# A change to a kernel

A Trainium2 kernel in raw Bass. Each change is traced through the code before it is run; then its result is given, and at the end why.

## The inputs

From the reference program:

~~~python
kernel_name = 'mk_dlrm_tower_d1_rec_r8_c7aa76'
~~~

The reference program's inputs, by name, type and shape:

~~~text
dense_ctx: float32 [1024, 16]
ids: int32 [1024, 32]
tbl_0: float32 [1000, 32]
tbl_1: float32 [125000, 32]
tbl_2: float32 [125000, 32]
tbl_3: float32 [12500, 32]
tbl_4: float32 [1000, 32]
tbl_5: float32 [125000, 32]
tbl_6: float32 [125000, 32]
tbl_7: float32 [1250, 32]
tbl_8: float32 [125000, 32]
tbl_9: float32 [1000, 32]
tbl_10: float32 [125000, 32]
tbl_11: float32 [125000, 32]
tbl_12: float32 [1250, 32]
tbl_13: float32 [1000, 32]
tbl_14: float32 [12500, 32]
tbl_15: float32 [1000, 32]
tbl_16: float32 [1250, 32]
tbl_17: float32 [12500, 32]
tbl_18: float32 [1250, 32]
tbl_19: float32 [1250, 32]
tbl_20: float32 [1250, 32]
tbl_21: float32 [12500, 32]
tbl_22: float32 [1000, 32]
tbl_23: float32 [1250, 32]
tbl_24: float32 [1000, 32]
tbl_25: float32 [1000, 32]
tbl_26: float32 [1000, 32]
tbl_27: float32 [12500, 32]
tbl_28: float32 [1250, 32]
tbl_29: float32 [1250, 32]
tbl_30: float32 [1250, 32]
tbl_31: float32 [12500, 32]
W_top1: float32 [272, 512]
b_top1: float32 [512]
W_top2: float32 [512, 256]
b_top2: float32 [256]
W_top3: float32 [256, 1]
L0_rec_filter_0: float32 [1, 1024, 128]
L0_rec_filter_1: float32 [1, 4096, 128]
~~~

## The kernel

This version passes the check below. Parts that the changes do not touch are left out, as marked.

~~~python
import concourse.bass as bass
from concourse import mybir
from contextlib import ExitStack
BATCH, FIELDS, WIDTH, MAPS = 1024, 32, 32, 128
DENSE, HID1, HID2 = 16, 512, 256
P = 128
BATCH_TILES = BATCH // P
TILES = 4
GROUPS_OF_BT = WIDTH // TILES
GROUPS = BATCH_TILES * GROUPS_OF_BT
COLS = TILES * P
# ... lines 12 to 19 stand in the diff
RING = 4
OWNER = "XVSSVSVS"
# ... lines 22 to 39 stand in the diff
    return sum(OWNER[k % FILLS] in owners for k in range(end))
def positive(count):
    return not isinstance(count, int) or count > 0
def dlrm_tower(nc, dense, ids, tables, w_top1, b_top1, w_top2, b_top2, w_top3, filter0, filter1, out):
    fp32, fp32r, int32 = mybir.dt.float32, mybir.dt.float32r, mybir.dt.int32
    ALU, ACT, AX = mybir.AluOpType, mybir.ActivationFunctionType, mybir.AxisListType
    with ExitStack() as ctx:
        def sb(name, shape, dt=fp32):
            return ctx.enter_context(nc.sbuf_tensor(name, shape, dt))
        def pb(name, dt=fp32):
            return ctx.enter_context(nc.psum_tensor(name, [P, COLS], dt))
        def sem(name):
# ... lines 52 to 62 stand in the diff
        filter1_full = sb("filter1_full", [P, FIELDS * MAPS])
        filter1_high = sb("filter1_high", [P, FIELDS * MAPS], fp32r)
        filter1_low = sb("filter1_low", [P, FIELDS * MAPS], fp32r)
# ... lines 66 to 70 left out
        ids_all = sb("ids_all", [P, BATCH_TILES, FIELDS], int32)
        ids_now = sb("ids_now", [P, FIELDS], int32)
# ... lines 73 to 82 stand in the diff
        pooled0 = gathered[:, :, :].rearrange("p f d -> p (f d)")
        lanes = sb("lanes", [P, 2, UNIT_H, COLS])
# ... lines 85 to 92 stand in the diff
        fold3 = sb("fold3", [P, 256])
        fold4 = sb("fold4", [P, 2, COLS])
        total = sb("total", [P, COLS])
        pooled0_wide = sb("pooled0_wide", [P, BATCH_TILES * COLS])
        pooled1_wide = filter1_full
        pooled1 = sb("pooled1", [P, BATCH])
        dense_in = sb("dense_in", [P, BATCH_TILES, P])
        in_order = embedded[:, :, :].rearrange("p f c -> p (f c)")
        hidden1 = in_order[:, 0:HID1 // P * BATCH].rearrange("p (k b) -> p k b", b=BATCH)
        hidden2 = in_order[:, HID1 // P * BATCH:(HID1 + HID2) // P * BATCH].rearrange(
            "p (k b) -> p k b", b=BATCH)
        rest = in_order[:, (HID1 + HID2) // P * BATCH:]
# ... lines 105 to 112 stand in the diff
        top_loaded = sem("top_loaded")
        rows_gathered = sem("rows_gathered")
        embedded_ready = sem("embedded_ready")
# ... lines 116 to 137 stand in the diff
        block_contracted = sem("block_contracted")
        maps_high_ready = sem("maps_high_ready")
        maps_low_ready = sem("maps_low_ready")
        pooled0_added = sem("pooled0_added")
# ... lines 142 to 151 left out
        top_turned_copied = sem("top_turned_copied")
        hidden_summed = sem("hidden_summed")
# ... lines 154 to 164 stand in the diff
                              ap=[[(FIELDS + 1) * MAPS, count], [apart * MAPS, 2], [1, MAPS]])
                queue.dma_start(pair_both[first:first + count, block_, :, :], src).then_inc(filter0_loaded, 16)
            half = FIELDS // 2
            diagonal = bass.AP(tensor=filter0.tensor, offset=0, ap=[[(FIELDS + 1) * MAPS, FIELDS], [1, MAPS]])
            queue.dma_start(pair_both[0:FIELDS, 0, 0, :], diagonal).then_inc(filter0_loaded, 16)
            for s in range(1, half):
                at = s % DIST * FIELDS
                load(s // DIST, at, FIELDS - s, s, (FIELDS - 1) * s)
                i = FIELDS - s
                load(s // DIST, at + i, s, (FIELDS + 1) * i + FIELDS * (s - FIELDS), (FIELDS - 1) * (FIELDS - s))
            for copy in range(4):
                load(FULL, copy * half, half, half, (FIELDS - 1) * half)
# ... lines 177 to 182 stand in the diff
            sp.dma_start(ids_all[:, :, :], ids.rearrange("(t p) f -> p t f", p=P)).then_inc(ids_loaded, 16)
            sp.dma_start(filter1_full[:, :].rearrange("m (h n) -> m h n", h=FIELDS),
                         filter1.rearrange("o (h m) n -> m (o h) n", m=MAPS)).then_inc(filter1_loaded, 16)
            sp.wait_ge(blanks_ready, 2)
            load_pairs(sp)
            sp.wait_ge(blanks_ready, 4)
            for k in range(2):
                sp.dma_start(top1[:, k, :], w_top1[k * P:(k + 1) * P, :]).then_inc(top_loaded, 16)
            sp.dma_start(top1[0:DENSE, 2, :], w_top1[2 * P:2 * P + DENSE, :]).then_inc(top_loaded, 16)
            sp.dma_start(top2[:, :, :], w_top2.rearrange("(k p) n -> p k n", p=P)).then_inc(top_loaded, 16)
            sp.dma_start(top3[:, :], w_top3.rearrange("(k p) n -> p (k n)", p=P),
                         allow_slow_non_contiguous=True).then_inc(top_loaded, 16)
            sp.dma_start(bias1[:, :], b_top1.rearrange("(k p) -> p k", p=P),
                         allow_slow_non_contiguous=True).then_inc(top_loaded, 16)
            sp.dma_start(bias2[:, :], b_top2.rearrange("(k p) -> p k", p=P),
# ... lines 198 to 207 stand in the diff
        @block.gpsimd
        def _(pool):
            nc.gpsimd.memset(identity[:, :], 1.0).then_inc(identity_blank, 1)
            pool.wait_ge(identity_blank, 1)
            nc.gpsimd.affine_select(out=identity[:, :], in_=identity[:, :], compare_op=ALU.is_equal,
                                    fill=0.0, base=0, pattern=[[-1, P]],
                                    channel_multiplier=1).then_inc(identity_ready, 1)
            def next_ids(bt):
                pool.wait_ge(ids_ready, bt) if positive(bt) else None
                nc.gpsimd.tensor_copy(ids_now[:, :], ids_all[:, bass.ds(bt, 1), :].rearrange(
                    "p t f -> p (t f)")).then_inc(ids_ready, 1)
                pool.wait_ge(ids_ready, bt + 1)
            def gather(f, landing):
                pool.indirect_dma_start(landing[:, f, 0:WIDTH], None, tables[f][:, :],
                                        bass.IndirectOffsetOnAxis(ap=ids_now[:, f:f + 1], axis=0)
                                        ).then_inc(rows_gathered, 16)
            def fold_tile(group, j, par):
                tile = group * TILES + j
                pool.wait_ge(bank_scaled, group * (TILES * ACT_BANKS) + (j + 1) * ACT_BANKS)
                if positive(tile):
                    pool.wait_ge(folded, tile * 4)
                nc.gpsimd.tensor_tensor(fold1[:, :], scaled[:, j % 2, 0:1024], scaled[:, j % 2, 1024:2048],
                                        ALU.add).then_inc(folded, 1)
                pool.wait_ge(folded, tile * 4 + 1)
                nc.gpsimd.tensor_tensor(fold2[:, :], fold1[:, 0:512], fold1[:, 512:1024],
                                        ALU.add).then_inc(folded, 1)
                pool.wait_ge(folded, tile * 4 + 2)
                nc.gpsimd.tensor_tensor(fold3[:, :], fold2[:, 0:256], fold2[:, 256:512],
                                        ALU.add).then_inc(folded, 1)
                pool.wait_ge(folded, tile * 4 + 3)
                if positive(group - 1):
                    pool.wait_ge(total_ready, group - 1)
                nc.gpsimd.tensor_tensor(fold4[:, par, j * MAPS:(j + 1) * MAPS], fold3[:, 0:MAPS],
                                        fold3[:, MAPS:2 * MAPS], ALU.add).then_inc(folded, 1)
            def batch_tile(bt, more):
                if more:
                    pool.wait_ge(rows_gathered, (bt + 1) * (16 * FIELDS))
                    if positive(bt):
                        pool.wait_ge(embedded_ready, bt * 16)
                    next_ids(bt + 1)
                for g in range(GROUPS_OF_BT):
                    for j in range(TILES):
                        fold_tile(bt * GROUPS_OF_BT + g, j, g % 2)
                        n = g * TILES + j
                        for f in range(3 * n // 2, 3 * (n + 1) // 2):
                            if more and f < FIELDS:
                                gather(f, gathered)
            pool.wait_ge(ids_loaded, 16)
            next_ids(0)
            for f in range(FIELDS):
                gather(f, embedded)
            batch_tile(0, True)
            with pool.Fori(1, BATCH_TILES - 1) as bt:
                batch_tile(bt, True)
# ... lines 262 to 279 stand in the diff
                if positive(G // GROUPS_OF_BT):
                    act.wait_ge(embedded_ready, G // GROUPS_OF_BT * 16)
                if positive(G - 1):
                    act.wait_ge(unit_added, (G - 1) * (TILES * DVE_UNITS))
# ... lines 284 to 319 stand in the diff
                    j, b = k // FILLS, k % FILLS
                    if OWNER[b] == "V":
                        continue
                    if b == 0 and positive(G * TILES + (j - 1)):
                        act.wait_ge(folded, G * (TILES * 4) + ((j - 2) * 4 + 1))
# ... lines 325 to 332 stand in the diff
                        if OWNER[b] == "X":
                            dst = extra[:, j % 2, c * MAPS:(c + 1) * MAPS]
                        else:
                            at = OWNER[:b].count("S") * COLS + c * MAPS
                            dst = scaled[:, j % 2, at:at + MAPS]
                        last = nc.scalar.activation(dst, inner[k % RING][:, c * MAPS:(c + 1) * MAPS],
                                                    ACT.Copy, scale=fields[:, par, j, h:h + 1])
                    last.then_inc(bank_scaled, 1)
                    if more1 and k == FIELDS_AFTER:
                        take_fields(G + 1, 1 - par)
                    if more1 and k == LAST_HIGH_AFTER:
# ... lines 344 to 366 stand in the diff
                group(pair * 2, 0, True, True)
                group(pair * 2 + 1, 1, True, True)
# ... lines 369 to 371 left out
            for n, (half, layer, o) in enumerate(mlp_steps):
                act.wait_ge(hidden_summed, n + 1)
                dst, bias = (hidden1, bias1) if layer == 1 else (hidden2, bias2)
                nc.scalar.activation(dst[:, o, half * 512:(half + 1) * 512], inner[n % RING][:, :],
                                     ACT.Relu, bias=bias[:, o:o + 1]).then_inc(hidden_ready, 1)
            for half in range(2):
                act.wait_ge(y_summed, half + 1)
                nc.scalar.activation(y_row[0:1, half * 512:(half + 1) * 512], turned[half][0:1, :],
                                     ACT.Copy).then_inc(y_ready, 1)
        @block.vector
# ... lines 382 to 398 stand in the diff
                                    ALU.add).then_inc(last_filter_steps, 1)
            nc.vector.memset(dense_in[:, :, :], 0.0).then_inc(blanks_ready, 1)
            nc.vector.memset(top1[:, 2, :], 0.0).then_inc(blanks_ready, 1)
            nc.vector.memset(last_pairs[2 * FIELDS:P, :].bitcast(fp32), 0.0).then_inc(last_filter_steps, 1)
            nc.vector.memset(pooled0_wide[:, :], 0.0).then_inc(pooled0_added, 1)
            dve.wait_ge(high_ready, 1)
            nc.vector.tensor_tensor(filter1_low[:, :], filter1_full[:, :],
                                    filter1_high[:, :].bitcast(fp32), ALU.subtract).then_inc(low_ready, 1)
# ... lines 407 to 417 stand in the diff
                                    ALU.mult).then_inc(last_filter_steps, 1)
            dve.wait_ge(last_filter_steps, 5)
# ... lines 420 to 455 stand in the diff
                nc.vector.tensor_tensor(lanes_half[:, :].rearrange("p (a n) -> p a n", a=2),
                                        lanes[:, par, 0:2, :], lanes[:, par, 2:4, :],
                                        ALU.add).then_inc(lanes_halved, 1)
            def sum_lanes(G):
                dve.wait_ge(lanes_halved, G + 1)
                nc.vector.tensor_tensor(lanes_sum[:, :], lanes_half[:, 0:COLS], lanes_half[:, COLS:2 * COLS],
                                        ALU.add).then_inc(lanes_summed, 1)
            def sum_total(G, par):
                dve.wait_ge(lanes_summed, G + 1)
                dve.wait_ge(folded, (G + 1) * (TILES * 4))
                nc.vector.tensor_tensor(total[:, :], lanes_sum[:, :], fold4[:, par, :],
                                        ALU.add).then_inc(total_ready, 1)
            def pool_total(G):
                dve.wait_ge(total_ready, G + 1)
                dve.wait_ge(pooled1_added, G + 1)
                acc = pooled1_wide[:, bass.ds(G // GROUPS_OF_BT * COLS, COLS)]
                nc.vector.scalar_tensor_tensor(out=acc, in0=total[:, :], scalar=0.0, in1=acc,
                                               op0=ALU.max, op1=ALU.add).then_inc(pooled1_added, 1)
            def group(G, par, more1, more2, folds=(), fold=None):
                folds = list(folds)
                for k in range(SLOTS):
# ... lines 477 to 479 left out
                    n_before = OWNER[:b].count("V") * UNIT_H
                    if n_before == 0:
                        dve.wait_ge(bank_scaled, G * (TILES * ACT_BANKS) + (j * ACT_BANKS + 1))
                        if positive(G - 1):
                            dve.wait_ge(lanes_halved, G - 1)
                    dve.wait_ge(inner_ready, G * SLOTS + (k + 1))
                    for c in range(UNIT_H):
                        h = b * UNIT_H + c
                        acc = lanes[:, par, c, j * MAPS:(j + 1) * MAPS]
                        before = extra[:, j % 2, c * MAPS:(c + 1) * MAPS] if n_before == 0 else acc
                        if n_before:
                            dve.wait_ge(unit_added, G * (TILES * DVE_UNITS)
                                        + (j * DVE_UNITS + n_before + c - UNIT_H + 1))
                        nc.vector.scalar_tensor_tensor(out=acc, in0=inner[k % RING][:, c * MAPS:(c + 1) * MAPS],
                                                       scalar=fields[:, par, j, h:h + 1], in1=before,
                                                       op0=ALU.mult, op1=ALU.add).then_inc(unit_added, 1)
                    if folds and k not in (LANES_AFTER, LANES_SUM_AFTER, TOTAL_AFTER, POOL_TOTAL_AFTER):
                        wide, narrow, bt = folds.pop(0)
                        fold(wide, narrow, bt, bt + 1)
                    if positive(G) and k == LANES_AFTER:
                        halve_lanes(G - 1, 1 - par)
                    if positive(G) and k == LANES_SUM_AFTER:
                        sum_lanes(G - 1)
                    if positive(G) and k == TOTAL_AFTER:
                        sum_total(G - 1, 1 - par)
                    if positive(G) and k == POOL_TOTAL_AFTER:
# ... lines 506 to 528 stand in the diff
            with dve.Fori(1, GROUPS // 2 - 1) as pair:
                group(pair * 2, 0, True, True)
                group(pair * 2 + 1, 1, True, True)
            def fold_pooled(wide, narrow, first, end):
                v = wide[:, first * COLS:end * COLS].rearrange("p (t j n) -> p t n j", j=TILES, n=P)
                nc.vector.tensor_reduce(narrow[:, first * P:end * P].rearrange("p (t n) -> p t n", n=P), v,
                                        AX.X, ALU.add).then_inc(pooled_folded, 1)
            def copy_turned(half):
                for src, dst in ((0, pooled1_t), (1, dense_t)):
                    dve.wait_ge(top_turned, half * 2 + src + 1)
                    nc.vector.tensor_copy(dst[:, half * 512:(half + 1) * 512],
                                          turned[src][:, :]).then_inc(top_turned_copied, 1)
            group(GROUPS - 2, 0, True, False)
            dve.wait_ge(pooled0_added, GROUPS + 1)
            half_tiles = BATCH_TILES // 2
            group(GROUPS - 1, 1, False, False,
                  [(wide, narrow, bt) for wide, narrow in ((pooled0_wide, pooled0), (pooled1_wide, pooled1))
                   for bt in range(half_tiles)], fold_pooled)
# ... lines 547 to 553 left out
            dve.wait_ge(pooled1_added, GROUPS + 1)
            fold_pooled(pooled1_wide, pooled1, BATCH_TILES - 1, BATCH_TILES)
# ... lines 556 to 613 stand in the diff
                                       + slots_of("V", k - RING + 1) * UNIT_H)
                        else:
                            pe.wait_ge(bank_scaled, G * (TILES * ACT_BANKS) + slots_of("SX", k - RING + 1))
                    high = maps_high[:, par, j * P:(j + 1) * P]
                    low = maps_low[:, par, j * P:(j + 1) * P]
                    cols = slice(b * COLS, (b + 1) * COLS)
                    y = inner[k % RING]
                    nc.tensor.matmul(y[:, :], low, filter1_high[:, cols], start=True, stop=False)
                    nc.tensor.matmul(y[:, :], high, filter1_low[:, cols], start=False, stop=False)
# ... lines 623 to 644 stand in the diff
                group(pair * 2, 0, True, True)
# ... lines 646 to 649 left out
            pe.wait_ge(unit_added, GROUPS * TILES * DVE_UNITS)
            pe.wait_ge(bank_scaled, GROUPS * TILES * ACT_BANKS)
            for half in range(2):
                pe.wait_ge(pooled_folded, 8 + 3 * half)
                if half:
                    pe.wait_ge(top_turned_copied, 2)
                for src in range(2):
                    for j in range(TILES):
                        bt = half * TILES + j
                        a = pooled1[:, bt * P:(bt + 1) * P] if src == 0 else dense_in[:, bt, :]
                        last = nc.tensor.transpose(turned[src][:, j * P:(j + 1) * P], a, identity[:, :])
                    last.then_inc(top_turned, 1)
                pe.wait_ge(top_turned_copied, 2 * (half + 1))
                cols = slice(half * 512, (half + 1) * 512)
                for n, (of_half, layer, o) in enumerate(mlp_steps):
                    if of_half != half:
# ... lines 666 to 674 left out
                    for k, (w, x) in enumerate(terms):
                        last = nc.tensor.matmul(inner[n % RING][:, :], w, x, start=(k == 0),
                                                stop=(k == len(terms) - 1))
                    last.then_inc(hidden_summed, 1)
            for half in range(2):
                pe.wait_ge(hidden_ready, len(mlp_steps) // 2 * (half + 1))
                for k in range(HID2 // P):
                    last = nc.tensor.matmul(turned[half][0:1, :], top3[:, k:k + 1],
                                            hidden2[:, k, half * 512:(half + 1) * 512],
                                            start=(k == 0), stop=(k == HID2 // P - 1))
                last.then_inc(y_summed, 1)
_INS = (["dense_ctx", "ids"] + [f"tbl_{f}" for f in range(FIELDS)]
        + ["W_top1", "b_top1", "W_top2", "b_top2", "W_top3", "L0_rec_filter_0", "L0_rec_filter_1"])
def kernel(**inputs):
# ... lines 689 to 694 left out
    for name in _INS:
        a = _np.ascontiguousarray(inputs[name])
        arrays[f"in_{name}"] = a
        ap[name] = nc.dram_tensor(f"in_{name}", a.shape, _mybir.dt.from_np(a.dtype), kind="ExternalInput").ap()
    out = nc.dram_tensor("out_y", (BATCH, 1), _mybir.dt.float32, kind="ExternalOutput").ap()
# ... lines 700 to 704 left out
~~~

## The check

Each version is built for the chip and then run in the instruction-level simulator with its race detector on. The run must end, and the outputs must be finite and agree with the reference within bounds. A version can fail by a data race, a semaphore race, a deadlock, NaN or inf, wrong values, a read of memory that it has not written, or a refusal by the build. The simulator fills memory that was never written with NaN and refuses most reads of bytes that still belong to an earlier tile.

## Change 1, to the kernel above

~~~diff
--- before.py
+++ after.py
@@ -12,8 +12,7 @@
 DIST = P // FIELDS
 BLOCKS = 5
 FULL = BLOCKS - 1
-WRAP = 52
-PAIR = 2
+SPLIT_BLOCKS = 2
 UNIT_H = COLS // MAPS
 FILLS = FIELDS // UNIT_H
 SLOTS = TILES * FILLS
@@ -22,18 +21,15 @@
 DVE_UNITS = OWNER.count("V") * UNIT_H
 ACT_BANKS = FILLS - OWNER.count("V")
 FOLD_BANKS = OWNER.count("S")
-PARTS_BANK, SPREAD_BANK = 2, {-1: 0, 0: 1, 1: 2, 2: 0, 3: 2, 4: 1}
-CONTRACT_AT = [3, 7, 12, 17, 24]
-SHIFT_AT = [28, 0, 3, 8, 13]
-TURN_AT, REPEAT_AT = 20, 26
-FIELDS_AFTER, LAST_HIGH_AFTER, MAPS_AFTER = 5, 19, 24
-HIGH_AFTER, PARTS_AFTER, REPEATED_AFTER = 11, 21, 27
+CONTRACT_AT = [5, 9, 14, 19, 25]
+TURN_AT = 10
+BLOCK_HIGH_AFTER = [0, 5]
+FIELDS_AFTER, LAST_HIGH_AFTER, MAPS_AFTER = 7, 21, 26
+EARLY_AFTER, TURNED_AFTER = 8, 13
 PAIRS_AFTER = [30, 1, 6, 12, 17]
-LAST_LOW_AFTER, SPLIT_AFTER, POOL_MAPS_AFTER, LOW_AFTER = 20, 25, 28, 14
-LANES_AFTER, LANES_SUM_AFTER, TOTAL_AFTER, POOL_TOTAL_AFTER = 4, 9, 14, 22
-VOCAB = [1000, 125000, 125000, 12500, 1000, 125000, 125000, 1250, 125000, 1000, 125000, 125000,
-         1250, 1000, 12500, 1000, 1250, 12500, 1250, 1250, 1250, 12500, 1000, 1250, 1000, 1000,
-         1000, 12500, 1250, 1250, 1250, 12500]
+BLOCK_LOW_AFTER = [1, 6]
+LAST_LOW_AFTER, SPLIT_AFTER, POOL_MAPS_AFTER = 22, 28, 30
+LANES_AFTER, LANES_SUM_AFTER, TOTAL_AFTER, POOL_TOTAL_AFTER = 4, 9, 14, 20
 def slots_of(owners, end):
     if end < 0:
         return slots_of(owners, end + SLOTS) - slots_of(owners, SLOTS)
@@ -52,11 +48,10 @@
             return ctx.enter_context(nc.semaphore(name))
         identity = sb("identity", [P, P])
         field_match = sb("field_match", [P, FIELDS])
-        match_wrapped = sb("match_wrapped", [P, PAIR, WRAP])
-        spread = sb("spread", [P, PAIR, 1 + BLOCKS, P], fp32r)
-        pair_filter = sb("pair_filter", [P, BLOCKS, MAPS])
+        pair_filter = sb("pair_filter", [P, FULL - SPLIT_BLOCKS, MAPS])
+        split_high = sb("split_high", [P, SPLIT_BLOCKS, MAPS], fp32r)
+        split_low = sb("split_low", [P, SPLIT_BLOCKS, MAPS], fp32r)
         last_high = sb("last_high", [P, MAPS], fp32r)
-        last_low = sb("last_low", [P, MAPS])
         last_filter = sb("last_filter", [P, MAPS], fp32r)
         takes_high = sb("takes_high", [P, 1])
         takes_low = sb("takes_low", [P, 1])
@@ -73,10 +68,12 @@
         gathered = sb("gathered", [P, FIELDS, WIDTH])
         embedded = sb("embedded", [P, FIELDS, BATCH_TILES * WIDTH])
         fields = sb("fields", [P, 2, TILES, FIELDS])
-        parts = sb("parts", [P, PAIR, PAIR, 2, FIELDS], fp32r)
-        parts_t = sb("parts_t", [P, PAIR * P], fp32r)
+        early = sb("early", [P, FIELDS, TILES])
+        early_t = sb("early_t", [P, P])
         repeated = sb("repeated", [P, COLS])
-        pairs = sb("pairs", [P, 2, COLS])
+        pairs = sb("pairs", [P, BLOCKS, COLS])
+        block_high = sb("block_high", [P, COLS], fp32r)
+        block_low = sb("block_low", [P, COLS], fp32r)
         last_pairs = sb("last_pairs", [P, COLS], fp32r)
         maps_high = sb("maps_high", [P, 2, COLS], fp32r)
         maps_low = sb("maps_low", [P, 2, COLS], fp32r)
@@ -85,8 +82,10 @@
         lanes_half = sb("lanes_half", [P, 2 * COLS])
         lanes_sum = sb("lanes_sum", [P, COLS])
         scaled = sb("scaled", [P, 2, FOLD_BANKS * COLS])
-        pair_both = scaled[:, :, :].rearrange("p j c -> p (j c)")[:, 0:BLOCKS * 2 * MAPS].rearrange(
-            "p (t a n) -> p t a n", t=BLOCKS, a=2)
+        setup = scaled[:, :, :].rearrange("p j c -> p (j c)")
+        pair_both = setup[:, 0:BLOCKS * 2 * MAPS].rearrange("p (t a n) -> p t a n", t=BLOCKS, a=2)
+        pair_sum = setup[:, BLOCKS * 2 * MAPS:BLOCKS * 3 * MAPS].rearrange("p (t n) -> p t n", t=BLOCKS)
+        last_low = setup[:, BLOCKS * 3 * MAPS:(BLOCKS * 3 + 1) * MAPS]
         extra = sb("extra", [P, 2, COLS])
         fold1 = sb("fold1", [P, 1024])
         fold2 = sb("fold2", [P, 512])
@@ -105,8 +104,8 @@
         pooled1_t, dense_t = rest[:, 0:BATCH], rest[:, BATCH:2 * BATCH]
         y_row = pooled1[0:1, :]
         inner = [pb(f"inner{i}") for i in range(RING)]
-        turned = [pb(f"turned{i}") for i in range(3)]
-        maps_sum = pb("maps_sum")
+        turned = [pb(f"turned{i}") for i in range(2)]
+        maps_sum = [pb(f"maps_sum{i}") for i in range(2)]
         ids_loaded = sem("ids_loaded")
         filter0_loaded = sem("filter0_loaded")
         filter1_loaded = sem("filter1_loaded")
@@ -116,22 +115,22 @@
         stored = sem("stored")
         identity_blank = sem("identity_blank")
         identity_ready = sem("identity_ready")
-        match_blank = sem("match_blank")
+        match_ready = sem("match_ready")
         blanks_ready = sem("blanks_ready")
         pair_filter_ready = sem("pair_filter_ready")
         high_ready = sem("high_ready")
         low_ready = sem("low_ready")
         ids_ready = sem("ids_ready")
-        match_ready = sem("match_ready")
-        spread_ready = sem("spread_ready")
         fields_ready = sem("fields_ready")
-        high_parts_ready = sem("high_parts_ready")
-        low_parts_ready = sem("low_parts_ready")
-        parts_turned = sem("parts_turned")
-        parts_ready = sem("parts_ready")
-        turned_ready = sem("turned_ready")
-        repeated_ready = sem("repeated_ready")
+        early_ready = sem("early_ready")
+        fields_turned = sem("fields_turned")
+        turned_copied = sem("turned_copied")
+        turned_stored = sem("turned_stored")
+        repeated_loaded = sem("repeated_loaded")
+        moved_loaded = [sem(f"moved_loaded{t}") for t in range(BLOCKS)]
         pairs_ready = sem("pairs_ready")
+        block_high_ready = sem("block_high_ready")
+        block_low_ready = sem("block_low_ready")
         last_high_ready = sem("last_high_ready")
         last_low_ready = sem("last_low_ready")
         last_filter_steps = sem("last_filter_steps")
@@ -154,11 +153,6 @@
         hidden_ready = sem("hidden_ready")
         y_summed = sem("y_summed")
         y_ready = sem("y_ready")
-        def distances(which, first, step):
-            a = match_wrapped[:, which, first:first + FIELDS]
-            return bass.AP(tensor=a.tensor, offset=a.offset, ap=[a.ap[0], [step, DIST], [1, FIELDS]])
-        def parts_by_tile(part):
-            return parts[:, :, :, part, :].rearrange("p m q f -> p q m f")
         def load_pairs(queue):
             def load(block_, first, count, row, apart):
                 src = bass.AP(tensor=filter0.tensor, offset=row * MAPS,
@@ -177,6 +171,7 @@
         PAIR_LOADS = 1 + 2 * (FIELDS // 2 - 1) + 4
         mlp_steps = [(half, layer, o) for half in range(2) for layer, outs in ((1, HID1), (2, HID2))
                      for o in range(outs // P)]
+        spare = nc.dram_tensor("spare", (2, 2 * FIELDS, COLS), fp32, kind="Internal").ap()
         block = ctx.enter_context(nc.Block())
         @block.sync
         def _(sp):
@@ -198,10 +193,39 @@
                          allow_slow_non_contiguous=True).then_inc(top_loaded, 16)
             sp.dma_start(dense_in[:, :, 0:DENSE],
                          dense.rearrange("(t p) f -> p t f", p=P)).then_inc(top_loaded, 16)
+            def spread_group(G, par):
+                base = spare[par, 0, 0:1]
+                def rows(first, step, count):
+                    return bass.AP(tensor=base.tensor, offset=base.offset + first * COLS,
+                                   ap=[[step * COLS, count], [COLS, FIELDS], [1, COLS]])
+                def write(copy):
+                    sp.dma_start(spare[par, copy * FIELDS:(copy + 1) * FIELDS, :].rearrange(
+                        "f (j s) -> (f j) s", s=P), early_t[:, :]).then_inc(turned_stored, 16)
+                sp.wait_ge(turned_copied, G + 1)
+                write(0)
+                if positive(G):
+                    sp.wait_ge(block_contracted, (G - 1) * BLOCKS + 1)
+                write(1)
+                sp.wait_ge(turned_stored, (G + 1) * 32)
+                for t in range(FULL):
+                    if t and positive(G):
+                        sp.wait_ge(block_contracted, (G - 1) * BLOCKS + (t + 1))
+                    sp.dma_start(pairs[:, t, :], rows(DIST * t, 1, DIST)).then_inc(moved_loaded[t], 16)
+                if positive(G):
+                    sp.wait_ge(pairs_ready, G * BLOCKS)
+                sp.dma_start(repeated[:, :], rows(0, 0, DIST)).then_inc(repeated_loaded, 16)
+                if positive(G):
+                    sp.wait_ge(last_low_ready, G)
+                sp.dma_start(pairs[0:2 * FIELDS, FULL, :], rows(DIST * FULL, 0, 2)).then_inc(moved_loaded[FULL], 16)
+            def batch_tile(bt, more):
+                for g in range(GROUPS_OF_BT):
+                    spread_group(bt * GROUPS_OF_BT + g, g % 2)
+            batch_tile(0, True)
             with sp.Fori(1, BATCH_TILES) as bt:
                 sp.wait_ge(rows_gathered, (bt + 1) * (16 * FIELDS))
                 sp.dma_start(embedded[:, :, bass.ds(bt * WIDTH, WIDTH)],
                              gathered[:, :, :]).then_inc(embedded_ready, 16)
+                batch_tile(bt, True)
             sp.wait_ge(y_ready, 2)
             sp.dma_start(out.rearrange("b o -> o b"), y_row[0:1, :]).then_inc(stored, 16)
             sp.wait_ge(stored, 16)
@@ -262,18 +286,12 @@
             batch_tile(BATCH_TILES - 1, False)
         @block.scalar
         def _(act):
-            act.wait_ge(match_ready, 4)
-            for which in range(PAIR):
-                nc.scalar.activation(spread[:, which, 0, :].rearrange("p (s f) -> p s f", s=DIST),
-                                     distances(which, 0, 0), ACT.Copy)
-                for t in range(BLOCKS):
-                    last = nc.scalar.activation(spread[:, which, 1 + t, :].rearrange("p (s f) -> p s f", s=DIST),
-                                                distances(which, DIST * t, 1 if t < FULL else 0), ACT.Copy)
-            last.then_inc(spread_ready, 1)
             act.wait_ge(filter1_loaded, 16)
             nc.scalar.activation(filter1_high[:, :], filter1_full[:, :], ACT.Copy).then_inc(high_ready, 1)
             act.wait_ge(pair_filter_ready, 1)
-            nc.scalar.activation(last_high[:, :], pair_filter[:, FULL, :], ACT.Copy).then_inc(high_ready, 1)
+            nc.scalar.activation(split_high[:, :, :], pair_sum[:, 0:SPLIT_BLOCKS, :],
+                                 ACT.Copy).then_inc(high_ready, 1)
+            nc.scalar.activation(last_high[:, :], pair_sum[:, FULL, :], ACT.Copy).then_inc(high_ready, 1)
             def rows_of(G):
                 return embedded[:, :, bass.ds(G * TILES, TILES)].rearrange("p f j -> p j f")
             def fields_can_be_taken(G):
@@ -284,36 +302,36 @@
                     act.wait_ge(bank_scaled, (G - 1) * (TILES * ACT_BANKS))
             def take_fields(G, par):
                 nc.scalar.activation(fields[:, par, :, :], rows_of(G), ACT.Copy).then_inc(fields_ready, 1)
-            def high_can_be_taken(G):
+            def early_can_be_taken(G):
                 if positive(G // GROUPS_OF_BT):
                     act.wait_ge(embedded_ready, G // GROUPS_OF_BT * 16)
                 if positive(G):
-                    act.wait_ge(parts_turned, G)
-            def take_high(G):
-                src = rows_of(G).rearrange("p (q m) f -> p q m f", m=PAIR)
-                nc.scalar.activation(parts_by_tile(0), src, ACT.Copy).then_inc(high_parts_ready, 1)
+                    act.wait_ge(fields_turned, G)
+            def take_early(G):
+                nc.scalar.activation(early[:, :, :], embedded[:, :, bass.ds(G * TILES, TILES)],
+                                     ACT.Copy).then_inc(early_ready, 1)
+            def take_block_high(G, t):
+                act.wait_ge(pairs_ready, G * BLOCKS + (t + 1))
+                if positive(G * BLOCKS + t):
+                    used = G * BLOCKS + t if t else (G - 1) * BLOCKS + SPLIT_BLOCKS
+                    act.wait_ge(block_contracted, used)
+                nc.scalar.activation(block_high[:, :], pairs[:, t, :], ACT.Copy).then_inc(block_high_ready, 1)
             def take_last_high(G):
                 act.wait_ge(pairs_ready, (G + 1) * BLOCKS)
                 if positive(G):
                     act.wait_ge(block_contracted, G * BLOCKS)
-                nc.scalar.activation(last_pairs[0:2 * FIELDS, :], pairs[0:2 * FIELDS, FULL % 2, :],
+                nc.scalar.activation(last_pairs[0:2 * FIELDS, :], pairs[0:2 * FIELDS, FULL, :],
                                      ACT.Copy).then_inc(last_high_ready, 1)
-            def take_parts(G):
-                act.wait_ge(parts_turned, G + 1)
+            def take_turned(G):
+                act.wait_ge(fields_turned, G + 1)
                 if positive(G):
-                    act.wait_ge(turned_ready, G * (BLOCKS + 1))
-                nc.scalar.activation(parts_t[:, :], turned[PARTS_BANK][:, 0:PAIR * P],
-                                     ACT.Copy).then_inc(parts_ready, 1)
-            def take_repeated(G):
-                act.wait_ge(turned_ready, G * (BLOCKS + 1) + 1)
-                if positive(G):
-                    act.wait_ge(pairs_ready, G * BLOCKS)
-                nc.scalar.activation(repeated[:, :], turned[SPREAD_BANK[-1]][:, :], ACT.Copy).then_inc(repeated_ready, 1)
+                    act.wait_ge(turned_stored, G * 32)
+                nc.scalar.activation(early_t[:, :], turned[0][:, 0:P], ACT.Copy).then_inc(turned_copied, 1)
             def take_maps(G, par):
                 act.wait_ge(block_contracted, (G + 1) * BLOCKS)
                 if positive(G - 1):
                     act.wait_ge(inner_ready, (G - 1) * SLOTS)
-                nc.scalar.activation(maps_high[:, par, :], maps_sum[:, :],
+                nc.scalar.activation(maps_high[:, par, :], maps_sum[par][:, :],
                                      ACT.Relu).then_inc(maps_high_ready, 1)
             def group(G, par, more1, more2):
                 for k in range(SLOTS):
@@ -325,8 +343,8 @@
                         act.wait_ge(unit_added, G * (TILES * DVE_UNITS) + ((j - 2) * DVE_UNITS + UNIT_H))
                     if more1 and k == FIELDS_AFTER:
                         fields_can_be_taken(G + 1)
-                    if more2 and k == HIGH_AFTER:
-                        high_can_be_taken(G + 2)
+                    if more2 and k == EARLY_AFTER:
+                        early_can_be_taken(G + 2)
                     act.wait_ge(inner_ready, G * SLOTS + (k + 1))
                     for c in range(UNIT_H):
                         h = b * UNIT_H + c
@@ -344,23 +362,23 @@
                         take_last_high(G + 1)
                     if more1 and k == MAPS_AFTER:
                         take_maps(G + 1, 1 - par)
-                    if more2 and k == HIGH_AFTER:
-                        take_high(G + 2)
-                    if more2 and k == PARTS_AFTER:
-                        take_parts(G + 2)
-                    if more2 and k == REPEATED_AFTER:
-                        take_repeated(G + 2)
+                    if more1 and k in BLOCK_HIGH_AFTER:
+                        take_block_high(G + 1, BLOCK_HIGH_AFTER.index(k))
+                    if more2 and k == EARLY_AFTER:
+                        take_early(G + 2)
+                    if more2 and k == TURNED_AFTER:
+                        take_turned(G + 2)
             act.wait_ge(rows_gathered, 16 * FIELDS)
-            take_high(0)
+            take_early(0)
             take_fields(0, 0)
-            take_parts(0)
-            high_can_be_taken(1)
-            take_high(1)
-            take_repeated(0)
+            take_turned(0)
+            early_can_be_taken(1)
+            take_early(1)
+            take_turned(1)
+            for t in range(SPLIT_BLOCKS):
+                take_block_high(0, t)
             take_last_high(0)
             take_maps(0, 0)
-            take_parts(1)
-            take_repeated(1)
             group(0, 0, True, True)
             group(1, 1, True, True)
             with act.Fori(1, GROUPS // 2 - 1) as pair:
@@ -382,17 +400,10 @@
         def _(dve):
             nc.vector.memset(pair_both[:, 0, 1, :], 0.0).then_inc(blanks_ready, 1)
             nc.vector.memset(pair_both[:, FULL, :, :], 0.0).then_inc(blanks_ready, 1)
-            nc.vector.memset(match_wrapped[:, :, :], 0.0).then_inc(match_blank, 1)
             dve.wait_ge(identity_ready, 1)
             nc.vector.tensor_reduce(field_match[:, :], identity[:, :].rearrange("p (q f) -> p f q", f=FIELDS),
-                                    AX.X, ALU.add).then_inc(match_blank, 1)
-            dve.wait_ge(match_blank, 2)
-            for which in range(PAIR):
-                rows = slice(which * P // 2, (which + 1) * P // 2)
-                nc.vector.tensor_copy(match_wrapped[rows, which, 0:FIELDS],
-                                      field_match[rows, :]).then_inc(match_ready, 1)
-                nc.vector.tensor_copy(match_wrapped[rows, which, FIELDS:WRAP],
-                                      field_match[rows, 0:WRAP - FIELDS]).then_inc(match_ready, 1)
+                                    AX.X, ALU.add).then_inc(match_ready, 1)
+            dve.wait_ge(match_ready, 1)
             nc.vector.tensor_reduce(takes_high[:, :], field_match[:, 0:FIELDS // 2], AX.X,
                                     ALU.add).then_inc(last_filter_steps, 1)
             nc.vector.tensor_reduce(takes_low[:, :], field_match[:, FIELDS // 2:FIELDS], AX.X,
@@ -407,11 +418,18 @@
             dve.wait_ge(low_ready, 1)
             nc.vector.memset(pooled1_wide[:, :], 0.0).then_inc(pooled1_added, 1)
             dve.wait_ge(filter0_loaded, 16 * PAIR_LOADS)
-            nc.vector.tensor_tensor(pair_filter[:, :, :], pair_both[:, :, 0, :], pair_both[:, :, 1, :],
+            nc.vector.tensor_tensor(pair_sum[:, :, :], pair_both[:, :, 0, :], pair_both[:, :, 1, :],
                                     ALU.add).then_inc(pair_filter_ready, 1)
+            if SPLIT_BLOCKS < FULL:
+                kept = pair_both[:, SPLIT_BLOCKS:FULL, :, :]
+                nc.vector.tensor_tensor(pair_filter[:, :, :], kept[:, :, 0, :], kept[:, :, 1, :],
+                                        ALU.add).then_inc(pair_filter_ready, 1)
             dve.wait_ge(high_ready, 2)
             dve.wait_ge(pair_filter_ready, 1)
-            nc.vector.tensor_tensor(last_low[:, :], pair_filter[:, FULL, :], last_high[:, :].bitcast(fp32),
+            nc.vector.tensor_tensor(split_low[:, :, :], pair_sum[:, 0:SPLIT_BLOCKS, :],
+                                    split_high[:, :, :].bitcast(fp32), ALU.subtract).then_inc(low_ready, 1)
+            dve.wait_ge(high_ready, 3)
+            nc.vector.tensor_tensor(last_low[:, :], pair_sum[:, FULL, :], last_high[:, :].bitcast(fp32),
                                     ALU.subtract).then_inc(last_filter_steps, 1)
             dve.wait_ge(last_filter_steps, 4)
             nc.vector.tensor_scalar(last_low[:, :], last_low[:, :], takes_low[:, 0:1], None,
@@ -420,36 +438,34 @@
             nc.vector.scalar_tensor_tensor(out=last_filter[:, :], in0=last_high[:, :].bitcast(fp32),
                                            scalar=takes_high[:, 0:1], in1=last_low[:, :],
                                            op0=ALU.mult, op1=ALU.add).then_inc(last_filter_steps, 1)
-            def low_parts(G):
-                dve.wait_ge(high_parts_ready, G + 1)
-                full = embedded[:, :, bass.ds(G * TILES, TILES)].rearrange(
-                    "p f (q m) -> p q m f", m=PAIR)
-                nc.vector.tensor_tensor(parts_by_tile(1), full, parts_by_tile(0).bitcast(fp32),
-                                        ALU.subtract).then_inc(low_parts_ready, 1)
             def make_pairs(G, t):
-                dve.wait_ge(turned_ready, G * (BLOCKS + 1) + (t + 2))
-                if t == 0:
-                    dve.wait_ge(repeated_ready, G + 1)
-                used = max(t - 1, 0)
-                if positive(G * BLOCKS + used):
-                    dve.wait_ge(block_contracted, G * BLOCKS + used)
-                nc.vector.tensor_tensor(pairs[:, t % 2, :], turned[SPREAD_BANK[t]][:, :], repeated[:, :],
+                rows = slice(0, P if t < FULL else 2 * FIELDS)
+                dve.wait_ge(repeated_loaded, (G + 1) * 16)
+                dve.wait_ge(moved_loaded[t], (G + 1) * 16)
+                nc.vector.tensor_tensor(pairs[rows, t, :], pairs[rows, t, :], repeated[rows, :],
                                         ALU.mult).then_inc(pairs_ready, 1)
+            def take_block_low(G, t):
+                dve.wait_ge(block_high_ready, G * SPLIT_BLOCKS + (t + 1))
+                if positive(G * BLOCKS + t):
+                    used = G * BLOCKS + t if t else (G - 1) * BLOCKS + SPLIT_BLOCKS
+                    dve.wait_ge(block_contracted, used)
+                nc.vector.tensor_tensor(block_low[:, :], pairs[:, t, :], block_high[:, :].bitcast(fp32),
+                                        ALU.subtract).then_inc(block_low_ready, 1)
             def take_last_low(G):
                 dve.wait_ge(last_high_ready, G + 1)
                 rows = slice(FIELDS, 2 * FIELDS)
-                nc.vector.tensor_tensor(last_pairs[rows, :], pairs[rows, FULL % 2, :],
+                nc.vector.tensor_tensor(last_pairs[rows, :], pairs[rows, FULL, :],
                                         last_pairs[rows, :].bitcast(fp32), ALU.subtract).then_inc(last_low_ready, 1)
             def split_maps(G, par):
                 dve.wait_ge(maps_high_ready, G + 1)
-                nc.vector.scalar_tensor_tensor(out=maps_low[:, par, :], in0=maps_sum[:, :], scalar=0.0,
+                nc.vector.scalar_tensor_tensor(out=maps_low[:, par, :], in0=maps_sum[par][:, :], scalar=0.0,
                                                in1=maps_high[:, par, :].bitcast(fp32), op0=ALU.max,
                                                op1=ALU.subtract).then_inc(maps_low_ready, 1)
-            def pool_maps(G):
+            def pool_maps(G, par):
                 dve.wait_ge(maps_high_ready, G + 1)
                 dve.wait_ge(pooled0_added, G + 1)
                 acc = pooled0_wide[:, bass.ds(G // GROUPS_OF_BT * COLS, COLS)]
-                nc.vector.scalar_tensor_tensor(out=acc, in0=maps_sum[:, :], scalar=0.0, in1=acc,
+                nc.vector.scalar_tensor_tensor(out=acc, in0=maps_sum[par][:, :], scalar=0.0, in1=acc,
                                                op0=ALU.max, op1=ALU.add).then_inc(pooled0_added, 1)
             def halve_lanes(G, par):
                 dve.wait_ge(unit_added, (G + 1) * (TILES * DVE_UNITS))
@@ -506,23 +522,23 @@
                         pool_total(G - 1)
                     if more1 and k in PAIRS_AFTER[1:]:
                         make_pairs(G + 1, PAIRS_AFTER.index(k))
+                    if more1 and k in BLOCK_LOW_AFTER:
+                        take_block_low(G + 1, BLOCK_LOW_AFTER.index(k))
                     if more1 and k == LAST_LOW_AFTER:
                         take_last_low(G + 1)
                     if more1 and k == SPLIT_AFTER:
                         split_maps(G + 1, 1 - par)
                     if more1 and k == POOL_MAPS_AFTER:
-                        pool_maps(G + 1)
-                    if more2 and k == LOW_AFTER:
-                        low_parts(G + 2)
+                        pool_maps(G + 1, 1 - par)
                     if more2 and k == PAIRS_AFTER[0]:
                         make_pairs(G + 2, 0)
-            low_parts(0)
-            low_parts(1)
             for t in range(BLOCKS):
                 make_pairs(0, t)
+                if t < SPLIT_BLOCKS:
+                    take_block_low(0, t)
             take_last_low(0)
             split_maps(0, 0)
-            pool_maps(0)
+            pool_maps(0, 0)
             make_pairs(1, 0)
             group(0, 0, True, True)
             group(1, 1, True, True)
@@ -556,58 +572,43 @@
             copy_turned(1)
         @block.tensor
         def _(pe):
-            def turn_parts(G):
-                pe.wait_ge(low_parts_ready, G + 1)
+            def turn_fields(G):
+                pe.wait_ge(early_ready, G + 1)
                 if positive(G):
-                    pe.wait_ge(pairs_ready, (G - 1) * BLOCKS + 4)
-                for m in range(PAIR):
-                    last = nc.tensor.transpose(turned[PARTS_BANK][:, m * P:(m + 1) * P],
-                                               parts[:, m, :, :, :].rearrange("p q a f -> p (q a f)").bitcast(fp32),
-                                               identity[:, :])
-                last.then_inc(parts_turned, 1)
-            def spread_fields(G, t):
-                if t == -1:
-                    pe.wait_ge(parts_ready, G + 1)
-                if t == 0 and positive(G):
-                    pe.wait_ge(pairs_ready, G * BLOCKS)
-                if t == 2:
-                    pe.wait_ge(repeated_ready, G + 1)
-                if t == 3:
-                    pe.wait_ge(pairs_ready, G * BLOCKS + 2)
-                if t == 4:
-                    pe.wait_ge(pairs_ready, G * BLOCKS + 1)
-                for which in range(PAIR):
-                    half = slice(which * PAIR * P, (which + 1) * PAIR * P)
-                    last = nc.tensor.matmul(turned[SPREAD_BANK[t]][:, half], spread[:, which, 1 + t, :],
-                                            parts_t[:, :], start=True, stop=True)
-                last.then_inc(turned_ready, 1)
-            def contract(G, t):
-                pe.wait_ge(pairs_ready, G * BLOCKS + (t + 1))
-                if t == 0 and positive(G):
-                    pe.wait_ge(maps_low_ready, G)
-                    pe.wait_ge(pooled0_added, G + 1)
-                nc.tensor.matmul(maps_sum[:, :], pair_filter[:, t, :], pairs[:, t % 2, :], start=(t == 0),
-                                 stop=False).then_inc(block_contracted, 1)
-            def contract_last(G):
+                    pe.wait_ge(turned_copied, G)
+                nc.tensor.transpose(turned[0][:, 0:P], early[:, :, :].rearrange("p f j -> p (f j)"),
+                                    identity[:, :]).then_inc(fields_turned, 1)
+            def contract(G, t, par):
+                if t == 0 and positive(G - 1):
+                    pe.wait_ge(maps_low_ready, G - 1)
+                    pe.wait_ge(pooled0_added, G)
+                if t < SPLIT_BLOCKS:
+                    pe.wait_ge(block_low_ready, G * SPLIT_BLOCKS + (t + 1))
+                    nc.tensor.matmul(maps_sum[par][:, :], split_high[:, t, :], block_low[:, :],
+                                     start=(t == 0), stop=False)
+                    nc.tensor.matmul(maps_sum[par][:, :], split_low[:, t, :], block_high[:, :],
+                                     start=False, stop=False)
+                    last = nc.tensor.matmul(maps_sum[par][:, :], split_high[:, t, :], block_high[:, :],
+                                            start=False, stop=False)
+                else:
+                    pe.wait_ge(pairs_ready, G * BLOCKS + (t + 1))
+                    last = nc.tensor.matmul(maps_sum[par][:, :], pair_filter[:, t - SPLIT_BLOCKS, :], pairs[:, t, :],
+                                            start=(t == 0), stop=False)
+                last.then_inc(block_contracted, 1)
+            def contract_last(G, par):
                 pe.wait_ge(last_low_ready, G + 1)
-                nc.tensor.matmul(maps_sum[:, :], last_filter[:, :], last_pairs[:, :], start=False,
+                nc.tensor.matmul(maps_sum[par][:, :], last_filter[:, :], last_pairs[:, :], start=False,
                                  stop=True).then_inc(block_contracted, 1)
             def group(G, par, more1, more2):
                 pe.wait_ge(maps_low_ready, G + 1)
                 for k in range(SLOTS):
                     j, b = k // FILLS, k % FILLS
                     if more1 and k in CONTRACT_AT[:FULL]:
-                        contract(G + 1, CONTRACT_AT.index(k))
+                        contract(G + 1, CONTRACT_AT.index(k), 1 - par)
                     if more1 and k == CONTRACT_AT[FULL]:
-                        contract_last(G + 1)
-                    if more1 and k in SHIFT_AT[1:]:
-                        spread_fields(G + 1, SHIFT_AT.index(k))
+                        contract_last(G + 1, 1 - par)
                     if more2 and k == TURN_AT:
-                        turn_parts(G + 2)
-                    if more2 and k == REPEAT_AT:
-                        spread_fields(G + 2, -1)
-                    if more2 and k == SHIFT_AT[0]:
-                        spread_fields(G + 2, 0)
+                        turn_fields(G + 2)
                     if positive(G * SLOTS + (k - RING + 1)):
                         if OWNER[(k - RING) % FILLS] == "V":
                             pe.wait_ge(unit_added, G * (TILES * DVE_UNITS)
@@ -623,22 +624,14 @@
                     nc.tensor.matmul(y[:, :], high, filter1_high[:, cols], start=False,
                                      stop=True).then_inc(inner_ready, 1)
             pe.wait_ge(identity_ready, 1)
-            pe.wait_ge(spread_ready, 1)
-            turn_parts(0)
-            for t in range(-1, 2):
-                spread_fields(0, t)
-            pe.wait_ge(pair_filter_ready, 1)
+            turn_fields(0)
+            turn_fields(1)
+            pe.wait_ge(pair_filter_ready, 2)
+            pe.wait_ge(low_ready, 2)
             for t in range(FULL):
-                if t + 2 < BLOCKS:
-                    spread_fields(0, t + 2)
-                contract(0, t)
-            turn_parts(1)
+                contract(0, t, 0)
             pe.wait_ge(last_filter_steps, 6)
-            contract_last(0)
-            spread_fields(1, -1)
-            spread_fields(1, 0)
-            pe.wait_ge(high_ready, 1)
-            pe.wait_ge(low_ready, 1)
+            contract_last(0, 0)
             group(0, 0, True, True)
             group(1, 1, True, True)
             with pe.Fori(1, GROUPS // 2 - 1) as pair:
~~~

### Trace

1. Hunks in order.
- Constants: `SPLIT_BLOCKS`, new slot positions; `VOCAB` and the spread tables go.
- SBUF: `spread`, `parts`, `parts_t`, `match_wrapped` go; `split_high/low`, `early`, `early_t`, `block_high/low` come; `pairs` grows to five slots; `pair_sum` and `last_low` alias `scaled`.
- PSUM: `turned` 3 to 2, `maps_sum` 1 to 2.
- Semaphores renamed; `moved_loaded` is one per block.
- DRAM `spare`; SP gets `spread_group`.
- ACT, DVE and PE take the matching producers and consumers; the setup waits change.

2. Space. PSUM: 4 `inner` + 2 `turned` + 2 `maps_sum` = 8 banks, exactly the eight there are. SBUF per partition: removed 416+6144+2560+512+1024+1024+4096 = 15776 bytes; added 1024·3+512·2+10240+2048·2 = 18432, so growth is 2656. The visible unchanged tensors sum to about 183080; top-layer weights and biases are in omitted lines, and shapes implied by their loads give about 10270. The total is near 211.8 thousand bytes against about 212,800 usable. Padding of the five tiny tensors to 32 bytes adds about 120. It fits by roughly 1 KiB, with the omitted lines as the uncertainty.

3. Do the slot positions survive the `continue` for other owners? V sits at b = 1, 4, 6. ACT positions 0, 5, 7, 8, 13, 21, 26 have remainders 0, 5, 7, 0, 5, 5, 2: none V. DVE positions 30,1,6,12,17,22,28,20,4,9,14 have remainders 6,1,6,4,1,6,4,4,4,1,6: all V. The last group has 12 V slots minus four reserved, so eight folds, matching 2·4. All run.

4. DRAM layout. `early[:, f, j]` turns into row 4f+j of `early_t`; `"f (j s) -> (f j) s"` puts it at `spare` row f, column j·128+s. Block t reads row 4t+s+f at partition 32s+f; the highest row is 12+3+31 = 46, and block 4 reaches 47, under 64, served by the second copy. Thus field f meets field f+d modulo 32, matching the filter loads. The source is shaped [4,32,512] and the destination [128,512]: same element count and order, partition in destination dim 0, last dim contiguous. Whether the builder wants equal shapes the Trainium skill does not say; this stays a small risk.

5. Can `write(0)` of G overwrite `spare[par]` while loads of G−2 still read? SP in `spread_group(G-1)` waited `pairs_ready` for (G−1)·5, so all five `make_pairs(G-2, t)` finished; each waited `moved_loaded[t]` and `repeated_loaded`. For G=2 that is 5. The reads have landed. Reading after writing is covered by `turned_stored` at (G+1)·32, the full count of both DMAs; no later increment is in flight, since ACT must first pass `turned_stored` G·32 before the next `early_t`.

6. `pairs` reuse. Load t=0 of G comes after `block_contracted` (G−1)·5+1, i.e. contract(G−1,0), which waited `block_low_ready`, hence both readers of slot 0. t=1 is the same with +2; t=2,3 are read by the matmul itself. Block 4 waits `last_low_ready` G, after both readers of it. `repeated` waits all five products of G−1. Each `moved_loaded` semaphore has one DMA outstanding, as does `repeated_loaded`; a wait cannot be met by a mixture.

7. `block_high/low`: for t=0 `used` is (G−1)·5+2, the last contract using them; for t=1 it is G·5+1. DVE's reading of `block_high` precedes that contract through `block_low_ready`. Closed.

8. `maps_sum[par]`: contract(G,0) waits `maps_low_ready` G−1 and `pooled0_added` G. The memset counts one, so pool_maps(G−2) brings it to G. For G=0,1 the banks are fresh. Reader and writer of one bank are ordered; ACT's read precedes DVE's by `maps_high_ready`. `turned[0]` is guarded by `fields_turned` and `turned_copied` both ways.

9. Setup. `high_ready` counts filter1_high, split_high, last_high; `low_ready` filter1_low, split_low. PE waits `low_ready` 2 and `pair_filter_ready` 2. The deleted `high_ready` 1 wait is implied, as DVE waited it before the subtraction. `last_filter_steps`: 2 reductions, 1 memset, subtract = 4, multiply = 5, final = 6. `setup` ends at 2048 of 4096 columns; ACT first writes `scaled` in group 0, after `take_maps(0,0)`, after contract_last, which needs `last_filter_steps` 6. All setup readers are done.

10. Deadlock in the prologue? ACT early(0) → PE turn(0) → ACT take_turned(0) → SP loads → DVE make_pairs(0,0). ACT early(1) needs `fields_turned` 1, PE turn(1) needs `turned_copied` 1, ACT take_turned(1) needs `turned_stored` 32, all available. Then block_high(0,0), block_low(0,0), contract(0,0), which releases block_high(0,1). last_high, last_low, contract_last, take_maps, split, pool follow. make_pairs(1,0) needs `spread_group(1)`, whose waits are contracts 1 to 4 of group 0 and `pairs_ready` 5: met.

11. A middle group G. ACT k=0 high(0), DVE k=1 low(0), PE k=5 contract; ACT k=5 high(1) needs that contract, issued before the k=5 matmul; DVE k=6 low(1); PE k=9. ACT early(G+2) k=8, PE turn k=10, ACT copy k=13. SP for G+2 then needs contract(G+1,3) at PE k=19 and product (G+1,4) at DVE k=17; DVE k=30 make_pairs(G+2,0) comes later. PE k=25 needs last_low, DVE k=22, needing last_high, ACT k=21, needing DVE k=17. ACT k=26, DVE k=28 and 30 follow. No cycle.

12. SP in-order queue across batch tiles: `spread_group(7)` finishes issuing in group 5 (`last_low_ready` 7 comes at DVE k=22). SP then waits `rows_gathered` 1024; Pool's last gather is at n=21, group 5 tile 1. ACT needs `embedded_ready` 16 only at group 6 k=8. Pool's later gathers wait for the copy. The last spread, 63, is fed by ACT in group 61 with `more2` true. It drains.

13. Operands. `make_pairs` works in place on one partition start; `take_last_low` uses start 32 throughout. PE pairs fp32r with fp32r for split blocks and fp32 with fp32 for blocks 2 and 3; one group per bank starts at the first low product and stops at contract_last. The low·low term dropped for two blocks is of the size already dropped in the second layer. `early`, `early_t` and the low rows of `last_pairs` are written before reading.

14. Weighing: no race, cycle or unwritten read was found. Remaining doubt is the tight SBUF sum and the differing DMA shapes, both for the build. The riskiest new access is the reuse of `spare[par]`, closed by `sp.wait_ge(pairs_ready, G * BLOCKS)`. The forecast is a pass.

Verdict before the run: it passes the check (chance of passing: 77 in 100).

### Result

The version passed the check.

## Why change 1 passed

A near version was refused by the build:

~~~text
AssertionError: ran out of SBUF while allocating tensor dense_in (dt.float32[128, 8, 128]); need 4096B, have 3008B (base=226336, top=229344)
  line 690, in kernel: dlrm_tower(nc, ap["dense_ctx"], ap["ids"], [ap[f"tbl_{f}"] for f in range(FIELDS)], ap["W_top1"],
  line 97, in dlrm_tower: dense_in = sb("dense_in", [P, BATCH_TILES, P])
  line 44, in sb: return ctx.enter_context(nc.sbuf_tensor(name, shape, dt))
~~~

From that version to this one (the hunks that bear on the fault; 4 others are left out):

~~~diff
--- before.py
+++ after.py
@@ -49,9 +49,8 @@
         identity = sb("identity", [P, P])
         field_match = sb("field_match", [P, FIELDS])
-        pair_filter = sb("pair_filter", [P, BLOCKS, MAPS])
+        pair_filter = sb("pair_filter", [P, FULL - SPLIT_BLOCKS, MAPS])
         split_high = sb("split_high", [P, SPLIT_BLOCKS, MAPS], fp32r)
         split_low = sb("split_low", [P, SPLIT_BLOCKS, MAPS], fp32r)
         last_high = sb("last_high", [P, MAPS], fp32r)
-        last_low = sb("last_low", [P, MAPS])
         last_filter = sb("last_filter", [P, MAPS], fp32r)
         takes_high = sb("takes_high", [P, 1])
@@ -84,6 +83,8 @@
         lanes_sum = sb("lanes_sum", [P, COLS])
         scaled = sb("scaled", [P, 2, FOLD_BANKS * COLS])
-        pair_both = scaled[:, :, :].rearrange("p j c -> p (j c)")[:, 0:BLOCKS * 2 * MAPS].rearrange(
-            "p (t a n) -> p t a n", t=BLOCKS, a=2)
+        setup = scaled[:, :, :].rearrange("p j c -> p (j c)")
+        pair_both = setup[:, 0:BLOCKS * 2 * MAPS].rearrange("p (t a n) -> p t a n", t=BLOCKS, a=2)
+        pair_sum = setup[:, BLOCKS * 2 * MAPS:BLOCKS * 3 * MAPS].rearrange("p (t n) -> p t n", t=BLOCKS)
+        last_low = setup[:, BLOCKS * 3 * MAPS:(BLOCKS * 3 + 1) * MAPS]
         extra = sb("extra", [P, 2, COLS])
         fold1 = sb("fold1", [P, 1024])
@@ -420,12 +419,16 @@
             nc.vector.memset(pooled1_wide[:, :], 0.0).then_inc(pooled1_added, 1)
             dve.wait_ge(filter0_loaded, 16 * PAIR_LOADS)
-            nc.vector.tensor_tensor(pair_filter[:, :, :], pair_both[:, :, 0, :], pair_both[:, :, 1, :],
+            nc.vector.tensor_tensor(pair_sum[:, :, :], pair_both[:, :, 0, :], pair_both[:, :, 1, :],
                                     ALU.add).then_inc(pair_filter_ready, 1)
+            if SPLIT_BLOCKS < FULL:
+                kept = pair_both[:, SPLIT_BLOCKS:FULL, :, :]
+                nc.vector.tensor_tensor(pair_filter[:, :, :], kept[:, :, 0, :], kept[:, :, 1, :],
+                                        ALU.add).then_inc(pair_filter_ready, 1)
             dve.wait_ge(high_ready, 2)
             dve.wait_ge(pair_filter_ready, 1)
-            nc.vector.tensor_tensor(split_low[:, :, :], pair_filter[:, 0:SPLIT_BLOCKS, :],
+            nc.vector.tensor_tensor(split_low[:, :, :], pair_sum[:, 0:SPLIT_BLOCKS, :],
                                     split_high[:, :, :].bitcast(fp32), ALU.subtract).then_inc(low_ready, 1)
             dve.wait_ge(high_ready, 3)
-            nc.vector.tensor_tensor(last_low[:, :], pair_filter[:, FULL, :], last_high[:, :].bitcast(fp32),
+            nc.vector.tensor_tensor(last_low[:, :], pair_sum[:, FULL, :], last_high[:, :].bitcast(fp32),
                                     ALU.subtract).then_inc(last_filter_steps, 1)
             dve.wait_ge(last_filter_steps, 4)
@@ -624,5 +627,5 @@
             turn_fields(0)
             turn_fields(1)
-            pe.wait_ge(pair_filter_ready, 1)
+            pe.wait_ge(pair_filter_ready, 2)
             pe.wait_ge(low_ready, 2)
             for t in range(FULL):
~~~

The tightest place is SBUF. The rule comes from the message: each tensor must fit between the allocator's `base` and `top`. The near version reached `dense_in`, the last SBUF tensor in the printed order, needing 4096 B with 3008 B left, so it was 1088 B short.

Two lines recover 2048 B. `pair_filter = sb("pair_filter", [P, FULL - SPLIT_BLOCKS, MAPS])` takes 1024 B instead of 2560 B. `last_low` loses its own 512 B and becomes a view of `setup`, which lies in `scaled`; `pair_sum` sits there too. `dense_in` then finds 5056 B, and 960 B remain.

The reuse of `scaled` is safe by order. `setup` uses columns 0 to 2047 of 4096. `contract_last(0, 0)` follows `pe.wait_ge(last_filter_steps, 6)`, and `take_maps(0, 0)` waits for that contraction before ACT's `group(0, 0, True, True)` first writes `scaled`. The second sum reads `pair_both` too, and `pe.wait_ge(pair_filter_ready, 2)` holds PE until it is done. The near run shows only the space limit; the aliased setup without these waits was not run.

The simulator's pass settles nothing about timing on the chip.

The trace in hindsight. The forecast was right. Step 2 decided it: removed 15776 B, added 18432 B, growth 2656 B, and all three recount exactly. Its "roughly 1 KiB" of room agrees with the 960 B that follow from the message. That total rested on left-out lines for the top-layer tensors, with shapes inferred from their loads. Step 9 closed the aliasing in `scaled`. No step's conclusion is false; step 5 only gives the bound before the next `early_t` one group low, as `take_turned(G + 1)` waits for `turned_stored` (G+1)·32 rather than G·32. The result settles the two build doubts of step 14: the space, and the DMA whose source is [4,32,512] against a [128,512] destination, which the build accepted and the simulator ran with right values.

To carry over. When a change to a nearly full SBUF adds per-partition tensors, add up the bytes up to the last allocation; where setup data is moved into a buffer used later, check that its last reader finishes before that buffer's first new write.
